# A change to a kernel

A Trainium2 kernel in Tile for eight cores. Each change is traced through the code before it is run; then its result is given, and at the end why.

## The inputs

From the reference program:

~~~python
kernel_name = 'mk_prb_d1_jaxref_r8_58ccf2'
~~~

The reference program's inputs, by name, type and shape, before any split over the cores:

~~~text
L0_attn_x: bfloat16 [2, 1024, 256]
L0_attn_W_q: bfloat16 [256, 256]
L0_attn_W_k: bfloat16 [256, 64]
L0_attn_W_v: bfloat16 [256, 64]
L0_attn_W_o: bfloat16 [256, 256]
L0_ffn_Wr: bfloat16 [256, 8]
L0_ffn_Wg: bfloat16 [8, 256, 256]
L0_ffn_Wu: bfloat16 [8, 256, 256]
L0_ffn_Wd: bfloat16 [8, 256, 256]
~~~

## The kernel

This version passes the check below.

~~~python
import math
import ml_dtypes
import numpy as np
import concourse.bass as bass
from concourse import mybir
BF = mybir.dt.bfloat16
F32 = mybir.dt.float32
ACT = mybir.ActivationFunctionType
ALU = mybir.AluOpType
AX = mybir.AxisListType
S = 1024
D = 256
NH = 16
NKV = 4
HD = 16
NE = 8
LIMIT = 7.0
EPS = 1e-5
def input_shard_spec():
    return {"L0_attn_x": ("core_a", None, None)}
def rope_tables():
    pos = np.arange(S, dtype=np.float64)
    half = HD // 2
    freq = 1.0 / 10000.0 ** (np.arange(half) / half)
    ang = pos[None, :] * freq[:, None]
    c = np.repeat(np.cos(ang), 2, axis=0)
    s = np.repeat(np.sin(ang), 2, axis=0)
    csk = np.tile(np.concatenate([c, s], 0), (4, 1))
    cos = np.tile(c, (8, 1))
    sin = np.tile(s, (8, 1))
    csk2 = np.concatenate([csk, csk], 1).astype(ml_dtypes.bfloat16)
    cs = np.stack([cos, sin], 1).astype(ml_dtypes.bfloat16)
    return csk2, cs
def kernel(tc, ins, outs):
    nc = tc.nc
    x_d = ins["L0_attn_x"]
    out_d = outs[0]
    csk_np, cs_np = rope_tables()
    csk_d = nc.inline_tensor(csk_np, name="rope_k")
    cs_d = nc.inline_tensor(cs_np, name="rope_q")
    id_d = nc.inline_tensor(np.eye(128).astype(ml_dtypes.bfloat16), name="ident128")
    from contextlib import ExitStack
    with ExitStack() as st:
        const = st.enter_context(tc.sbuf_pool(name="const", bufs=1))
        work = st.enter_context(tc.sbuf_pool(name="work", bufs=2))
        epool = st.enter_context(tc.sbuf_pool(name="epool", bufs=4))
        ps = st.enter_context(tc.psum_pool(name="ps", bufs=1))
        def sc_tile(dt=F32, shape=None):
            return ps.tile(shape or [128, 2, 512], dt, tag="sc", bufs=3, name="sc")
        def ff_tile(shape, dt=F32):
            return ps.tile(shape, dt, tag="ff", bufs=1, name="ff")
        pid = nc.sync.partition_id()
        x_sb = const.tile([128, 8, D], BF, name="x_sb")
        offs = [nc.sync.snap(((pid + b) % 4) * 256) for b in range(4)]
        for b in range(4):
            nc.sync.dma_start(
                out=x_sb[:, 2 * b:2 * b + 2, :],
                in_=x_d[0, bass.ds(offs[b], 256), :].rearrange("(t p) d -> p t d", p=128))
        csk = const.tile([128, S], BF, name="csk")
        cs = const.tile([128, 2, 256], BF, name="cs")
        nc.sync.dma_start(out=cs[:], in_=cs_d[:, :, bass.ds(offs[0], 256)])
        nc.sync.dma_start(out=csk[:], in_=csk_d[:, bass.ds(offs[0], S)])
        wq = const.tile([128, 2, D], BF, name="wq")
        wk = const.tile([128, 2, 64], BF, name="wk")
        wv = const.tile([128, 2, 64], BF, name="wv")
        wr = const.tile([128, 2, NE], BF, name="wr")
        wo = const.tile([128, 2, D], BF, name="wo")
        ident = const.tile([128, 128], BF, name="ident")
        kp = "(k p) n -> p k n"
        nc.scalar.dma_start(out=wq[:], in_=ins["L0_attn_W_q"].rearrange(kp, p=128))
        nc.scalar.dma_start(out=wk[:], in_=ins["L0_attn_W_k"].rearrange(kp, p=128))
        nc.scalar.dma_start(out=ident[:], in_=id_d[:, :])
        nc.scalar.dma_start(out=wv[:], in_=ins["L0_attn_W_v"].rearrange(kp, p=128))
        nc.scalar.dma_start(out=wr[:], in_=ins["L0_ffn_Wr"].rearrange(kp, p=128))
        wg = const.tile([128, NE, 2, D], BF, name="wg")
        wu = const.tile([128, NE, 2, D], BF, name="wu")
        wd = const.tile([128, NE, 2, D], BF, name="wd")
        for e0 in range(0, NE, 2):
            for w, nm in ((wg, "L0_ffn_Wg"), (wu, "L0_ffn_Wu")):
                nc.sync.dma_start(out=w[:, e0:e0 + 2], in_=ins[nm][e0:e0 + 2].rearrange("e (k p) n -> p e k n", p=128))
        nc.sync.dma_start(out=wd[:], in_=ins["L0_ffn_Wd"].rearrange("e (k p) n -> p e k n", p=128))
        nc.sync.dma_start(out=wo[:], in_=ins["L0_attn_W_o"].rearrange(kp, p=128))
        eps_t = const.tile([128, 1], F32, name="eps_t")
        nc.vector.memset(eps_t[:], EPS)
        ones = const.tile([128, 128], BF, name="ones")
        nc.vector.memset(ones[:], 1.0)
        vaug = const.tile([128, 8, NKV, HD + 1], BF, name="vaug")
        nc.vector.memset(vaug[:], 1.0)
        wqa = const.tile([128, 2, NH, 2, HD], BF, name="wqa")
        wqb = const.tile([128, 2, NH, 2, HD], BF, name="wqb")
        wq_h = wq[:].rearrange("p k (h d) -> p (k h) d", d=HD)
        wqa_v = wqa[:].rearrange("p k h u d -> p (k h) u d")
        wqb_v = wqb[:].rearrange("p k h u (i two) -> p (k h) u i two", two=2)
        wq_p = wq[:].rearrange("p k (h i two) -> p (k h) i two", two=2, i=8)
        for u in range(2):
            nc.gpsimd.tensor_copy(out=wqa_v[:, :, u, :], in_=wq_h)
            nc.gpsimd.tensor_scalar(out=wqb_v[:, :, u, :, 0], in0=wq_p[:, :, :, 1], scalar1=-1.0, scalar2=0.0, op0=ALU.mult, op1=ALU.add)
            nc.gpsimd.tensor_copy(out=wqb_v[:, :, u, :, 1], in_=wq_p[:, :, :, 0])
        wkx = const.tile([128, 2, NKV, 2, HD], BF, name="wkx")
        wk_h = wk[:].rearrange("p k (h d) -> p (k h) d", d=HD)
        wkx_v = wkx[:].rearrange("p k h u d -> p (k h) u d")
        wkx_p = wkx[:].rearrange("p k h u (i two) -> p (k h) u i two", two=2)
        wk_p = wk[:].rearrange("p k (h i two) -> p (k h) i two", two=2, i=8)
        nc.vector.tensor_copy(out=wkx_v[:, :, 0, :], in_=wk_h)
        nc.vector.tensor_scalar(out=wkx_p[:, :, 1, :, 0], in0=wk_p[:, :, :, 1], scalar1=-1.0, scalar2=None, op0=ALU.mult)
        nc.vector.tensor_copy(out=wkx_p[:, :, 1, :, 1], in_=wk_p[:, :, :, 0])
        stats = const.tile([128, 8, 6], F32, name="stats")
        mv = const.tile([128, 8, 2], F32, name="mv")
        rstd = const.tile([128, 8], F32, name="rstd")
        nmr = const.tile([128, 8], F32, name="nmr")
        xn = const.tile([128, 8, D], BF, name="xn")
        xnT = const.tile([128, 2, S], BF, name="xnT")
        xT = const.tile([128, 2, 256], BF, name="xT")
        def ln_block(b):
            t0, t1 = 2 * b, 2 * b + 2
            for t in range(t0, t1):
                nc.vector.bn_stats(out=stats[:, t, :], in_=x_sb[:, t, :])
            for t in range(t0, t1):
                nc.vector.bn_aggr(out=mv[:, t, :], in_=stats[:, t, :])
            nc.scalar.activation(rstd[:, t0:t1], mv[:, t0:t1, 1], ACT.Sqrt, bias=eps_t[:], scale=1.0)
            nc.vector.reciprocal(rstd[:, t0:t1], rstd[:, t0:t1])
            nc.vector.scalar_tensor_tensor(nmr[:, t0:t1], mv[:, t0:t1, 0], -1.0, rstd[:, t0:t1], ALU.mult, ALU.mult)
            nc.vector.tensor_scalar(out=xn[:, t0, :], in0=x_sb[:, t0, :], scalar1=rstd[:, t0:t0 + 1], scalar2=nmr[:, t0:t0 + 1], op0=ALU.mult, op1=ALU.add)
            nc.scalar.activation(xn[:, t0 + 1, :], x_sb[:, t0 + 1, :], ACT.Identity, bias=nmr[:, t0 + 1:t0 + 2], scale=rstd[:, t0 + 1:t0 + 2])
        def transposes(dst, src, tiles):
            n = len(tiles)
            pt = sc_tile(BF, [128, 2, n, 128])
            for k in range(2):
                for j, t in enumerate(tiles):
                    nc.tensor.transpose(pt[:, k, j, :], src[:, t, k * 128:(k + 1) * 128], ident[:])
            nc.vector.tensor_copy(out=dst, in_=pt[:].rearrange("p k t c -> p k (t c)"))
        kk = const.tile([128, S], BF, name="kk")
        def kproj(c0, n):
            pk = sc_tile(F32, [128, n])
            for k in range(2):
                nc.tensor.matmul(pk[:], wkx[:, k].rearrange("p h u d -> p (h u d)"), xnT[:, k, c0:c0 + n], start=(k == 0), stop=(k == 1))
            nc.vector.tensor_tensor(kk[:, c0:c0 + n], pk[:], csk[:, c0:c0 + n], ALU.mult)
        def vproj(t0, n):
            pv = sc_tile(F32, [128, n, 64])
            for t in range(n):
                for k in range(2):
                    nc.tensor.matmul(pv[:, t, :], xnT[:, k, (t0 + t) * 128:(t0 + t + 1) * 128], wv[:, k, :], start=(k == 0), stop=(k == 1))
            nc.vector.tensor_copy(out=vaug[:, t0:t0 + n, :, 0:HD], in_=pv[:].rearrange("p t (g d) -> p t g d", d=HD))
        qq = const.tile([128, 4, 256], BF, name="qq")
        qa = const.tile([128, 4, 256], BF, name="qa")
        qb = const.tile([128, 4, 256], BF, name="qb")
        def qproj():
            for wsrc, dst, ci in ((wqa, qa, 0), (wqb, qb, 1)):
                pq = sc_tile(F32, [128, 4, 256])
                for rep in range(4):
                    for k in range(2):
                        nc.tensor.matmul(pq[:, rep, :], wsrc[:, k, rep * 4:rep * 4 + 4].rearrange("p h u d -> p (h u d)"), xnT[:, k, 0:256], start=(k == 0), stop=(k == 1))
                nc.vector.tensor_tensor(dst[:], pq[:], cs[:, ci, :].unsqueeze(1).to_broadcast([128, 4, 256]), ALU.mult)
            nc.vector.tensor_tensor(qq[:], qa[:], qb[:], ALU.add)
        ln_block(0)
        transposes(xnT[:, :, 0:256], xn, [0, 1])
        kproj(0, 256)
        qproj()
        for b in range(1, 4):
            ln_block(b)
        for b in range(1, 4):
            transposes(xnT[:, :, 256 * b:256 * b + 256], xn, [2 * b, 2 * b + 1])
            kproj(256 * b, 256)
        vproj(0, 8)
        transposes(xT[:], x_sb, [0, 1])
        prt = ff_tile([128, 3, NE])
        for t in range(2):
            for k in range(2):
                nc.tensor.matmul(prt[:, t, :], xT[:, k, t * 128:(t + 1) * 128], wr[:, k, :], start=(k == 0), stop=(k == 1))
        for k in range(2):
            nc.tensor.matmul(prt[:, 2, :], ones[:], wr[:, k, :], start=(k == 0), stop=(k == 1))
        rt = const.tile([128, 3, NE], F32, name="rt")
        nc.vector.tensor_copy(out=rt[:], in_=prt[:])
        lg = const.tile([128, 2, NE], F32, name="lg")
        mx = const.tile([128, 2, 8], F32, name="mx")
        negm = const.tile([128, 2], F32, name="negm")
        for t in range(2):
            nc.vector.tensor_scalar(out=negm[:, t:t + 1], in0=mv[:, t, 0:1], scalar1=-1.0, scalar2=None, op0=ALU.mult)
            nc.vector.scalar_tensor_tensor(lg[:, t, :], rt[:, 2, :], negm[:, t:t + 1], rt[:, t, :], ALU.mult, ALU.add)
            nc.vector.tensor_scalar(out=lg[:, t, :], in0=lg[:, t, :], scalar1=rstd[:, t:t + 1], scalar2=None, op0=ALU.mult)
            nc.vector.max(out=mx[:, t, :], in_=lg[:, t, :])
        ex = const.tile([128, 2, NE], F32, name="ex")
        msk = const.tile([128, 2, NE], F32, name="msk")
        nm1 = const.tile([128, 2], F32, name="nm1")
        den2 = const.tile([128, 2], F32, name="den2")
        wgt = const.tile([128, 2, NE], BF, name="wgt")
        nc.vector.tensor_scalar(out=nm1[:], in0=mx[:, :, 0], scalar1=-1.0, scalar2=None, op0=ALU.mult)
        for t in range(2):
            nc.scalar.activation(ex[:, t, :], lg[:, t, :], ACT.Exp, bias=nm1[:, t:t + 1], scale=1.0)
            nc.vector.scalar_tensor_tensor(msk[:, t, :], lg[:, t, :], mx[:, t, 1:2], ex[:, t, :], ALU.is_ge, ALU.mult)
        nc.vector.tensor_reduce(out=den2[:], in_=msk[:], axis=AX.X, op=ALU.add)
        nc.vector.reciprocal(den2[:], den2[:])
        nc.vector.tensor_tensor(wgt[:], msk[:], den2[:].unsqueeze(2).to_broadcast([128, 2, NE]), ALU.mult)
        wbc = const.tile([128, NE, 256], BF, name="wbc")
        for e0 in range(0, NE, 4):
            pw = sc_tile(F32, [128, 4, 256])
            for e in range(4):
                for t in range(2):
                    nc.tensor.matmul(pw[:, e, t * 128:(t + 1) * 128], wgt[:, t, e0 + e:e0 + e + 1].to_broadcast([128, 128]), ident[:], start=True, stop=True)
            nc.vector.tensor_scalar(out=wbc[:, e0:e0 + 4, :], in0=pw[:], scalar1=0.5, scalar2=None, op0=ALU.mult)
        act_t = const.tile([128, 2, NE, 2, 128], BF, name="act_t")
        fin = const.tile([128, 2, D], BF, name="fin")
        attn = const.tile([128, 2, NH, HD], BF, name="attn")
        def ffn_piece(h, e):
            gu = ff_tile([128, 2, 2, 128])
            for m, w in enumerate((wg, wu)):
                for c in range(2):
                    for k in range(2):
                        nc.tensor.matmul(gu[:, m, c, :], w[:, e, k, c * 128:(c + 1) * 128], xnT[:, k, h * 128:(h + 1) * 128], start=(k == 0), stop=(k == 1))
            g = work.tile([128, 2, 128], BF, tag="g", bufs=3, name="g")
            u = work.tile([128, 2, 128], BF, tag="u", bufs=3, name="u")
            nc.vector.tensor_copy(out=g[:], in_=gu[:, 0])
            nc.vector.tensor_tensor(u[:], gu[:, 1], wbc[:, e, h * 128:(h + 1) * 128].unsqueeze(1).to_broadcast([128, 2, 128]), ALU.mult)
            t = work.tile([128, 2, 128], F32, tag="t", bufs=3, name="t")
            nc.scalar.activation(t[:], g[:], ACT.Tanh, scale=0.5)
            a = work.tile([128, 2, 128], BF, tag="a", bufs=3, name="a")
            nc.vector.scalar_tensor_tensor(a[:], t[:], 1.0, g[:], ALU.add, ALU.mult)
            nc.vector.tensor_scalar(out=a[:], in0=a[:], scalar1=2 * LIMIT, scalar2=-2 * LIMIT, op0=ALU.min, op1=ALU.max)
            nc.gpsimd.tensor_tensor(act_t[:, h, e], a[:], u[:], ALU.mult)
        def down(h):
            o = ff_tile([128, D])
            for e in range(NE):
                for c in range(2):
                    nc.tensor.matmul(o[:], act_t[:, h, e, c, :], wd[:, e, c, :], start=(e == 0 and c == 0), stop=False)
            return o
        def scores(h, kt):
            bufs = [sc_tile(), sc_tile()]
            for g in range(4):
                p0 = 32 * g
                nc.tensor.matmul(bufs[g // 2][:, g % 2, :], kk[p0:p0 + 32, kt * 128:(kt + 1) * 128], qq[p0:p0 + 32, :, h * 128:(h + 1) * 128], start=True, stop=True)
            return bufs
        def expo(sc):
            e = epool.tile([128, 2, 4, 128], BF, tag="e", name="e")
            nc.scalar.activation(e[:].rearrange("p g r q -> p (g r q)"), sc[:].rearrange("p g q -> p (g q)"), ACT.Exp, scale=0.25)
            return e
        def av_step(av, e, kt, pair):
            for gi in range(2):
                g = 2 * pair + gi
                for rep in range(4):
                    hd = rep * 4 + g
                    nc.tensor.matmul(av[:, hd, :], e[:, gi, rep, :], vaug[:, kt, g, :], start=(kt == 0 and pair == 0 and gi == 0 and rep == 0), stop=(kt == 7), skip_group_check=True)
        def attn_norm(h, av):
            rec = work.tile([128, NH], F32, tag="rec", name="rec")
            nc.vector.reciprocal(rec[:], av[:, :, HD])
            nc.vector.tensor_tensor(attn[:, h], av[:, :, 0:HD], rec[:].unsqueeze(2).to_broadcast([128, NH, HD]), ALU.mult)
        def attn_out(h, o):
            pt = sc_tile(BF, [128, 2, 128])
            av_flat = attn[:, h].rearrange("p n d -> p (n d)")
            for k in range(2):
                nc.tensor.transpose(pt[:, k, :], av_flat[:, k * 128:(k + 1) * 128], ident[:])
            aT = work.tile([128, 2, 128], BF, tag="aT", name="aT")
            nc.vector.tensor_copy(out=aT[:], in_=pt[:])
            for k in range(2):
                nc.tensor.matmul(o[:], aT[:, k, :], wo[:, k, :], start=False, stop=(k == 1))
            nc.vector.tensor_tensor(fin[:, h, :], o[:], x_sb[:, h, :], ALU.add)
        for h in range(2):
            av = ps.tile([128, NH, HD + 1], F32, tag="av", bufs=1, name="av")
            nxt = scores(h, 0)
            for kt in range(8):
                cur = nxt
                es = [expo(cur[0]), expo(cur[1])]
                if kt < 7:
                    nxt = scores(h, kt + 1)
                for p in range(2):
                    av_step(av, es[p], kt, p)
                ffn_piece(h, kt)
            o = down(h)
            attn_norm(h, av)
            attn_out(h, o)
        every = const.tile([128, 8, 2, D], BF, name="every")
        with tc.collective(replica_groups=[list(range(8))], shared_outs=[every[:]], sems=1) as cc:
            (recv,) = cc.sems
            cc.remote_dma_broadcast_einops(every[:].rearrange("p r t d -> p r (t d)"), fin[:].rearrange("p t d -> p (t d)"), remote_sem=recv, repeat="R p f -> S p R f")
            cc.wait_inc(recv, 16, acquire=[every[:]])
        nc.sync.dma_start(out=out_d.rearrange("b (r t p) d -> p (b r) t d", p=128, t=2), in_=every[:])
~~~

## The check

Each version is built for the chip and then run in the instruction-level simulator with its race detector on. The run must end, and the outputs must be finite and agree with the reference within bounds. A version can fail by a data race, a semaphore race, a deadlock, NaN or inf, wrong values, a read of memory that it has not written, or a refusal by the build. The simulator fills memory that was never written with NaN and refuses most reads of bytes that still belong to an earlier tile. Tile gives a tile its slot at its first write; tiles of one tag take their slots in the order in which the code first writes them, while other ready work may be reordered; a deadlock over slots is found when the kernel is built.

## Change 1, to the kernel above

~~~diff
--- before.py
+++ after.py
@@ -42,24 +42,27 @@
     from contextlib import ExitStack
     with ExitStack() as st:
         const = st.enter_context(tc.sbuf_pool(name="const", bufs=1))
-        work = st.enter_context(tc.sbuf_pool(name="work", bufs=2))
-        epool = st.enter_context(tc.sbuf_pool(name="epool", bufs=4))
+        work = st.enter_context(tc.sbuf_pool(name="work", bufs=3))
+        epool = st.enter_context(tc.sbuf_pool(name="epool", bufs=8))
         ps = st.enter_context(tc.psum_pool(name="ps", bufs=1))
-        def sc_tile(dt=F32, shape=None):
-            return ps.tile(shape or [128, 2, 512], dt, tag="sc", bufs=3, name="sc")
-        def ff_tile(shape, dt=F32):
-            return ps.tile(shape, dt, tag="ff", bufs=1, name="ff")
+        count = [0]
+        def bank(b, shape, dt=F32):
+            count[0] += 1
+            return ps.tile(shape, dt, offset=2048 * b, name="ps%d" % count[0])
+        x_sb = const.tile([128, 8, D], BF, name="x_sb")
+        cs = const.tile([128, 2, 256], BF, name="cs")
+        csk = const.tile([128, S], BF, name="csk")
         pid = nc.sync.partition_id()
-        x_sb = const.tile([128, 8, D], BF, name="x_sb")
-        offs = [nc.sync.snap(((pid + b) % 4) * 256) for b in range(4)]
-        for b in range(4):
-            nc.sync.dma_start(
-                out=x_sb[:, 2 * b:2 * b + 2, :],
-                in_=x_d[0, bass.ds(offs[b], 256), :].rearrange("(t p) d -> p t d", p=128))
-        csk = const.tile([128, S], BF, name="csk")
-        cs = const.tile([128, 2, 256], BF, name="cs")
-        nc.sync.dma_start(out=cs[:], in_=cs_d[:, :, bass.ds(offs[0], 256)])
-        nc.sync.dma_start(out=csk[:], in_=csk_d[:, bass.ds(offs[0], S)])
+        off = nc.sync.snap((pid % 4) * 256)
+        def load_x(b, o):
+            nc.sync.dma_start(out=x_sb[:, 2 * b:2 * b + 2, :], in_=x_d[0, bass.ds(o, 256), :].rearrange("(t p) d -> p t d", p=128))
+        load_x(0, off)
+        offs = [off] + [nc.sync.snap(((pid + b) % 4) * 256) for b in range(1, 4)]
+        load_x(1, offs[1])
+        nc.sync.dma_start(out=cs[:], in_=cs_d[:, :, bass.ds(off, 256)])
+        nc.sync.dma_start(out=csk[:], in_=csk_d[:, bass.ds(off, S)])
+        load_x(2, offs[2])
+        load_x(3, offs[3])
         wq = const.tile([128, 2, D], BF, name="wq")
         wk = const.tile([128, 2, 64], BF, name="wk")
         wv = const.tile([128, 2, 64], BF, name="wv")
@@ -75,35 +78,17 @@
         wg = const.tile([128, NE, 2, D], BF, name="wg")
         wu = const.tile([128, NE, 2, D], BF, name="wu")
         wd = const.tile([128, NE, 2, D], BF, name="wd")
+        ek = "e (k p) n -> p e k n"
         for e0 in range(0, NE, 2):
-            for w, nm in ((wg, "L0_ffn_Wg"), (wu, "L0_ffn_Wu")):
-                nc.sync.dma_start(out=w[:, e0:e0 + 2], in_=ins[nm][e0:e0 + 2].rearrange("e (k p) n -> p e k n", p=128))
-        nc.sync.dma_start(out=wd[:], in_=ins["L0_ffn_Wd"].rearrange("e (k p) n -> p e k n", p=128))
+            for w, nm in ((wg, "L0_ffn_Wg"), (wu, "L0_ffn_Wu"), (wd, "L0_ffn_Wd")):
+                nc.sync.dma_start(out=w[:, e0:e0 + 2], in_=ins[nm][e0:e0 + 2].rearrange(ek, p=128))
         nc.sync.dma_start(out=wo[:], in_=ins["L0_attn_W_o"].rearrange(kp, p=128))
         eps_t = const.tile([128, 1], F32, name="eps_t")
-        nc.vector.memset(eps_t[:], EPS)
         ones = const.tile([128, 128], BF, name="ones")
-        nc.vector.memset(ones[:], 1.0)
         vaug = const.tile([128, 8, NKV, HD + 1], BF, name="vaug")
-        nc.vector.memset(vaug[:], 1.0)
         wqa = const.tile([128, 2, NH, 2, HD], BF, name="wqa")
         wqb = const.tile([128, 2, NH, 2, HD], BF, name="wqb")
-        wq_h = wq[:].rearrange("p k (h d) -> p (k h) d", d=HD)
-        wqa_v = wqa[:].rearrange("p k h u d -> p (k h) u d")
-        wqb_v = wqb[:].rearrange("p k h u (i two) -> p (k h) u i two", two=2)
-        wq_p = wq[:].rearrange("p k (h i two) -> p (k h) i two", two=2, i=8)
-        for u in range(2):
-            nc.gpsimd.tensor_copy(out=wqa_v[:, :, u, :], in_=wq_h)
-            nc.gpsimd.tensor_scalar(out=wqb_v[:, :, u, :, 0], in0=wq_p[:, :, :, 1], scalar1=-1.0, scalar2=0.0, op0=ALU.mult, op1=ALU.add)
-            nc.gpsimd.tensor_copy(out=wqb_v[:, :, u, :, 1], in_=wq_p[:, :, :, 0])
         wkx = const.tile([128, 2, NKV, 2, HD], BF, name="wkx")
-        wk_h = wk[:].rearrange("p k (h d) -> p (k h) d", d=HD)
-        wkx_v = wkx[:].rearrange("p k h u d -> p (k h) u d")
-        wkx_p = wkx[:].rearrange("p k h u (i two) -> p (k h) u i two", two=2)
-        wk_p = wk[:].rearrange("p k (h i two) -> p (k h) i two", two=2, i=8)
-        nc.vector.tensor_copy(out=wkx_v[:, :, 0, :], in_=wk_h)
-        nc.vector.tensor_scalar(out=wkx_p[:, :, 1, :, 0], in0=wk_p[:, :, :, 1], scalar1=-1.0, scalar2=None, op0=ALU.mult)
-        nc.vector.tensor_copy(out=wkx_p[:, :, 1, :, 1], in_=wk_p[:, :, :, 0])
         stats = const.tile([128, 8, 6], F32, name="stats")
         mv = const.tile([128, 8, 2], F32, name="mv")
         rstd = const.tile([128, 8], F32, name="rstd")
@@ -111,120 +96,154 @@
         xn = const.tile([128, 8, D], BF, name="xn")
         xnT = const.tile([128, 2, S], BF, name="xnT")
         xT = const.tile([128, 2, 256], BF, name="xT")
-        def ln_block(b):
-            t0, t1 = 2 * b, 2 * b + 2
-            for t in range(t0, t1):
-                nc.vector.bn_stats(out=stats[:, t, :], in_=x_sb[:, t, :])
-            for t in range(t0, t1):
-                nc.vector.bn_aggr(out=mv[:, t, :], in_=stats[:, t, :])
+        kk = const.tile([128, S], BF, name="kk")
+        qq = const.tile([128, 4, 256], BF, name="qq")
+        lg = const.tile([128, 2, NE], F32, name="lg")
+        wgt = const.tile([128, 2, NE], BF, name="wgt")
+        wbc = const.tile([128, NE, 256], BF, name="wbc")
+        act_t = const.tile([128, 2, NE, 2, 128], BF, name="act_t")
+        fin = const.tile([128, 2, D], BF, name="fin")
+        attn = const.tile([128, 2, NH, HD], BF, name="attn")
+        every = const.tile([128, 2, 8, D], BF, name="every")
+        def prep_weights():
+            nc.gpsimd.memset(eps_t[:], EPS)
+            nc.gpsimd.memset(ones[:], 1.0)
+            nc.gpsimd.memset(vaug[:, :, :, HD:HD + 1], 1.0)
+            wqa_v = wqa[:].rearrange("p k h u d -> p (k h) u d")
+            wq_h = wq[:].rearrange("p k (h d) -> p (k h) d", d=HD).unsqueeze(2).to_broadcast([128, 2 * NH, 2, HD])
+            nc.scalar.copy(out=wqa_v, in_=wq_h)
+            wqb_v = wqb[:].rearrange("p k h u (i two) -> p (k h) u i two", two=2)
+            wq_p = wq[:].rearrange("p k (h i two) -> p (k h) i two", two=2, i=8)
+            for u in range(2):
+                nc.gpsimd.tensor_copy(out=wqb_v[:, :, u, :, 1], in_=wq_p[:, :, :, 0])
+                nc.vector.tensor_scalar(out=wqb_v[:, :, u, :, 0], in0=wq_p[:, :, :, 1], scalar1=-1.0, scalar2=None, op0=ALU.mult)
+            wkx_v = wkx[:].rearrange("p k h u d -> p (k h) u d")
+            wkx_p = wkx[:].rearrange("p k h u (i two) -> p (k h) u i two", two=2)
+            wk_h = wk[:].rearrange("p k (h d) -> p (k h) d", d=HD)
+            wk_p = wk[:].rearrange("p k (h i two) -> p (k h) i two", two=2, i=8)
+            nc.vector.tensor_copy(out=wkx_v[:, :, 0, :], in_=wk_h)
+            nc.vector.tensor_scalar(out=wkx_p[:, :, 1, :, 0], in0=wk_p[:, :, :, 1], scalar1=-1.0, scalar2=None, op0=ALU.mult)
+            nc.vector.tensor_copy(out=wkx_p[:, :, 1, :, 1], in_=wk_p[:, :, :, 0])
+        def ln_stats(t):
+            nc.vector.bn_stats(out=stats[:, t, :], in_=x_sb[:, t, :])
+        def ln_aggr(t):
+            nc.vector.bn_aggr(out=mv[:, t, :], in_=stats[:, t, :])
+        def ln_sqrt(t0, t1):
             nc.scalar.activation(rstd[:, t0:t1], mv[:, t0:t1, 1], ACT.Sqrt, bias=eps_t[:], scale=1.0)
+        def ln_rstd(t0, t1):
             nc.vector.reciprocal(rstd[:, t0:t1], rstd[:, t0:t1])
             nc.vector.scalar_tensor_tensor(nmr[:, t0:t1], mv[:, t0:t1, 0], -1.0, rstd[:, t0:t1], ALU.mult, ALU.mult)
-            nc.vector.tensor_scalar(out=xn[:, t0, :], in0=x_sb[:, t0, :], scalar1=rstd[:, t0:t0 + 1], scalar2=nmr[:, t0:t0 + 1], op0=ALU.mult, op1=ALU.add)
-            nc.scalar.activation(xn[:, t0 + 1, :], x_sb[:, t0 + 1, :], ACT.Identity, bias=nmr[:, t0 + 1:t0 + 2], scale=rstd[:, t0 + 1:t0 + 2])
-        def transposes(dst, src, tiles):
+        def ln_norm(eng, t):
+            if eng is nc.scalar:
+                eng.activation(xn[:, t, :], x_sb[:, t, :], ACT.Identity, bias=nmr[:, t:t + 1], scale=rstd[:, t:t + 1])
+            else:
+                eng.tensor_scalar(out=xn[:, t, :], in0=x_sb[:, t, :], scalar1=rstd[:, t:t + 1], scalar2=nmr[:, t:t + 1], op0=ALU.mult, op1=ALU.add)
+        def transposes(b, dst, src, tiles, eng):
             n = len(tiles)
-            pt = sc_tile(BF, [128, 2, n, 128])
-            for k in range(2):
-                for j, t in enumerate(tiles):
+            pt = bank(b, [128, 2, n, 128], BF)
+            for j, t in enumerate(tiles):
+                for k in range(2):
                     nc.tensor.transpose(pt[:, k, j, :], src[:, t, k * 128:(k + 1) * 128], ident[:])
-            nc.vector.tensor_copy(out=dst, in_=pt[:].rearrange("p k t c -> p k (t c)"))
-        kk = const.tile([128, S], BF, name="kk")
-        def kproj(c0, n):
-            pk = sc_tile(F32, [128, n])
+            view = pt[:].rearrange("p k t c -> p k (t c)")
+            if eng is nc.scalar:
+                eng.copy(out=dst, in_=view)
+            else:
+                eng.tensor_copy(out=dst, in_=view)
+        def kproj(b, c0, n):
+            pk = bank(b, [128, n])
             for k in range(2):
                 nc.tensor.matmul(pk[:], wkx[:, k].rearrange("p h u d -> p (h u d)"), xnT[:, k, c0:c0 + n], start=(k == 0), stop=(k == 1))
-            nc.vector.tensor_tensor(kk[:, c0:c0 + n], pk[:], csk[:, c0:c0 + n], ALU.mult)
-        def vproj(t0, n):
-            pv = sc_tile(F32, [128, n, 64])
+            return lambda: nc.vector.tensor_tensor(kk[:, c0:c0 + n], pk[:], csk[:, c0:c0 + n], ALU.mult)
+        def vproj(b, t0, n):
+            pv = bank(b, [128, n, 64])
             for t in range(n):
                 for k in range(2):
                     nc.tensor.matmul(pv[:, t, :], xnT[:, k, (t0 + t) * 128:(t0 + t + 1) * 128], wv[:, k, :], start=(k == 0), stop=(k == 1))
-            nc.vector.tensor_copy(out=vaug[:, t0:t0 + n, :, 0:HD], in_=pv[:].rearrange("p t (g d) -> p t g d", d=HD))
-        qq = const.tile([128, 4, 256], BF, name="qq")
-        qa = const.tile([128, 4, 256], BF, name="qa")
-        qb = const.tile([128, 4, 256], BF, name="qb")
-        def qproj():
-            for wsrc, dst, ci in ((wqa, qa, 0), (wqb, qb, 1)):
-                pq = sc_tile(F32, [128, 4, 256])
-                for rep in range(4):
-                    for k in range(2):
-                        nc.tensor.matmul(pq[:, rep, :], wsrc[:, k, rep * 4:rep * 4 + 4].rearrange("p h u d -> p (h u d)"), xnT[:, k, 0:256], start=(k == 0), stop=(k == 1))
-                nc.vector.tensor_tensor(dst[:], pq[:], cs[:, ci, :].unsqueeze(1).to_broadcast([128, 4, 256]), ALU.mult)
-            nc.vector.tensor_tensor(qq[:], qa[:], qb[:], ALU.add)
-        ln_block(0)
-        transposes(xnT[:, :, 0:256], xn, [0, 1])
-        kproj(0, 256)
-        qproj()
-        for b in range(1, 4):
-            ln_block(b)
-        for b in range(1, 4):
-            transposes(xnT[:, :, 256 * b:256 * b + 256], xn, [2 * b, 2 * b + 1])
-            kproj(256 * b, 256)
-        vproj(0, 8)
-        transposes(xT[:], x_sb, [0, 1])
-        prt = ff_tile([128, 3, NE])
-        for t in range(2):
+            return lambda: nc.scalar.copy(out=vaug[:, t0:t0 + n, :, 0:HD], in_=pv[:].rearrange("p t (g d) -> p t g d", d=HD))
+        def qproj(b, h, second):
+            pq = bank(b, [128, 4, 128])
+            src = wqb if second else wqa
+            for rep in range(4):
+                for k in range(2):
+                    lhsT = src[:, k, rep * 4:rep * 4 + 4].rearrange("p h u d -> p (h u d)")
+                    nc.tensor.matmul(pq[:, rep, :], lhsT, xnT[:, k, h * 128:(h + 1) * 128], start=(k == 0), stop=(k == 1))
+            q = work.tile([128, 4, 128], BF, tag="q%d" % second, bufs=2, name="q%d" % second)
+            tab = cs[:, 1 if second else 0, h * 128:(h + 1) * 128].unsqueeze(1).to_broadcast([128, 4, 128])
+            return q, lambda: nc.vector.tensor_tensor(q[:], pq[:], tab, ALU.mult)
+        def qadd(h, qa, qb):
+            nc.vector.tensor_tensor(qq[:, :, h * 128:(h + 1) * 128], qa[:], qb[:], ALU.add)
+        def router_logits(b):
+            prt = bank(b, [128, 3, NE])
+            for t in range(2):
+                for k in range(2):
+                    nc.tensor.matmul(prt[:, t, :], xT[:, k, t * 128:(t + 1) * 128], wr[:, k, :], start=(k == 0), stop=(k == 1))
             for k in range(2):
-                nc.tensor.matmul(prt[:, t, :], xT[:, k, t * 128:(t + 1) * 128], wr[:, k, :], start=(k == 0), stop=(k == 1))
-        for k in range(2):
-            nc.tensor.matmul(prt[:, 2, :], ones[:], wr[:, k, :], start=(k == 0), stop=(k == 1))
-        rt = const.tile([128, 3, NE], F32, name="rt")
-        nc.vector.tensor_copy(out=rt[:], in_=prt[:])
-        lg = const.tile([128, 2, NE], F32, name="lg")
-        mx = const.tile([128, 2, 8], F32, name="mx")
-        negm = const.tile([128, 2], F32, name="negm")
-        for t in range(2):
-            nc.vector.tensor_scalar(out=negm[:, t:t + 1], in0=mv[:, t, 0:1], scalar1=-1.0, scalar2=None, op0=ALU.mult)
-            nc.vector.scalar_tensor_tensor(lg[:, t, :], rt[:, 2, :], negm[:, t:t + 1], rt[:, t, :], ALU.mult, ALU.add)
-            nc.vector.tensor_scalar(out=lg[:, t, :], in0=lg[:, t, :], scalar1=rstd[:, t:t + 1], scalar2=None, op0=ALU.mult)
-            nc.vector.max(out=mx[:, t, :], in_=lg[:, t, :])
-        ex = const.tile([128, 2, NE], F32, name="ex")
-        msk = const.tile([128, 2, NE], F32, name="msk")
-        nm1 = const.tile([128, 2], F32, name="nm1")
-        den2 = const.tile([128, 2], F32, name="den2")
-        wgt = const.tile([128, 2, NE], BF, name="wgt")
-        nc.vector.tensor_scalar(out=nm1[:], in0=mx[:, :, 0], scalar1=-1.0, scalar2=None, op0=ALU.mult)
-        for t in range(2):
-            nc.scalar.activation(ex[:, t, :], lg[:, t, :], ACT.Exp, bias=nm1[:, t:t + 1], scale=1.0)
-            nc.vector.scalar_tensor_tensor(msk[:, t, :], lg[:, t, :], mx[:, t, 1:2], ex[:, t, :], ALU.is_ge, ALU.mult)
-        nc.vector.tensor_reduce(out=den2[:], in_=msk[:], axis=AX.X, op=ALU.add)
-        nc.vector.reciprocal(den2[:], den2[:])
-        nc.vector.tensor_tensor(wgt[:], msk[:], den2[:].unsqueeze(2).to_broadcast([128, 2, NE]), ALU.mult)
-        wbc = const.tile([128, NE, 256], BF, name="wbc")
-        for e0 in range(0, NE, 4):
-            pw = sc_tile(F32, [128, 4, 256])
-            for e in range(4):
+                nc.tensor.matmul(prt[:, 2, :], ones[:], wr[:, k, :], start=(k == 0), stop=(k == 1))
+            rt = const.tile([128, 3, NE], F32, name="rt")
+            mx = const.tile([128, 2, 8], F32, name="mx")
+            negm = const.tile([128, 2], F32, name="negm")
+            nm1 = const.tile([128, 2], F32, name="nm1")
+            nc.vector.tensor_copy(out=rt[:], in_=prt[:])
+            nc.vector.tensor_scalar(out=negm[:], in0=mv[:, 0:2, 0], scalar1=-1.0, scalar2=None, op0=ALU.mult)
+            for t in range(2):
+                nc.vector.scalar_tensor_tensor(lg[:, t, :], rt[:, 2, :], negm[:, t:t + 1], rt[:, t, :], ALU.mult, ALU.add)
+            nc.vector.tensor_tensor(lg[:], lg[:], rstd[:, 0:2].unsqueeze(2).to_broadcast([128, 2, NE]), ALU.mult)
+            for t in range(2):
+                nc.vector.max(out=mx[:, t, :], in_=lg[:, t, :])
+            nc.vector.tensor_scalar(out=nm1[:], in0=mx[:, :, 0], scalar1=-1.0, scalar2=None, op0=ALU.mult)
+            return mx, nm1
+        def router_exp(nm1):
+            ex = const.tile([128, 2, NE], F32, name="ex")
+            for t in range(2):
+                nc.scalar.activation(ex[:, t, :], lg[:, t, :], ACT.Exp, bias=nm1[:, t:t + 1], scale=1.0)
+            return ex
+        def router_weights(mx, ex):
+            msk = const.tile([128, 2, NE], F32, name="msk")
+            den2 = const.tile([128, 2], F32, name="den2")
+            for t in range(2):
+                nc.vector.scalar_tensor_tensor(msk[:, t, :], lg[:, t, :], mx[:, t, 1:2], ex[:, t, :], ALU.is_ge, ALU.mult)
+            nc.vector.tensor_reduce(out=den2[:], in_=msk[:], axis=AX.X, op=ALU.add)
+            nc.vector.reciprocal(den2[:], den2[:])
+            nc.vector.tensor_tensor(wgt[:], msk[:], den2[:].unsqueeze(2).to_broadcast([128, 2, NE]), ALU.mult)
+        def w_broadcast(b, e0):
+            pw = bank(b, [128, 2, 256])
+            for e in range(2):
                 for t in range(2):
                     nc.tensor.matmul(pw[:, e, t * 128:(t + 1) * 128], wgt[:, t, e0 + e:e0 + e + 1].to_broadcast([128, 128]), ident[:], start=True, stop=True)
-            nc.vector.tensor_scalar(out=wbc[:, e0:e0 + 4, :], in0=pw[:], scalar1=0.5, scalar2=None, op0=ALU.mult)
-        act_t = const.tile([128, 2, NE, 2, 128], BF, name="act_t")
-        fin = const.tile([128, 2, D], BF, name="fin")
-        attn = const.tile([128, 2, NH, HD], BF, name="attn")
-        def ffn_piece(h, e):
-            gu = ff_tile([128, 2, 2, 128])
+            nc.vector.tensor_scalar(out=wbc[:, e0:e0 + 2, :], in0=pw[:], scalar1=0.5, scalar2=None, op0=ALU.mult)
+        def ffn_mm(p):
+            h, e = divmod(p, NE)
+            gu = bank(7, [128, 2, 2, 128])
             for m, w in enumerate((wg, wu)):
                 for c in range(2):
                     for k in range(2):
                         nc.tensor.matmul(gu[:, m, c, :], w[:, e, k, c * 128:(c + 1) * 128], xnT[:, k, h * 128:(h + 1) * 128], start=(k == 0), stop=(k == 1))
-            g = work.tile([128, 2, 128], BF, tag="g", bufs=3, name="g")
-            u = work.tile([128, 2, 128], BF, tag="u", bufs=3, name="u")
-            nc.vector.tensor_copy(out=g[:], in_=gu[:, 0])
-            nc.vector.tensor_tensor(u[:], gu[:, 1], wbc[:, e, h * 128:(h + 1) * 128].unsqueeze(1).to_broadcast([128, 2, 128]), ALU.mult)
-            t = work.tile([128, 2, 128], F32, tag="t", bufs=3, name="t")
-            nc.scalar.activation(t[:], g[:], ACT.Tanh, scale=0.5)
-            a = work.tile([128, 2, 128], BF, tag="a", bufs=3, name="a")
-            nc.vector.scalar_tensor_tensor(a[:], t[:], 1.0, g[:], ALU.add, ALU.mult)
+            return gu
+        def ffn_evac(p, gu):
+            g = work.tile([128, 2, 2, 128], BF, tag="gu", name="gu_sb")
+            nc.vector.tensor_copy(out=g[:], in_=gu[:])
+            return g
+        def ffn_tanh(g):
+            t = work.tile([128, 2, 128], F32, tag="t", name="t")
+            nc.scalar.activation(t[:], g[:, 0], ACT.Tanh, scale=0.5)
+            return t
+        def ffn_post(p, g, t, eng):
+            h, e = divmod(p, NE)
+            a = work.tile([128, 2, 128], BF, tag="a", name="a")
+            nc.vector.scalar_tensor_tensor(a[:], t[:], 1.0, g[:, 0], ALU.add, ALU.mult)
             nc.vector.tensor_scalar(out=a[:], in0=a[:], scalar1=2 * LIMIT, scalar2=-2 * LIMIT, op0=ALU.min, op1=ALU.max)
-            nc.gpsimd.tensor_tensor(act_t[:, h, e], a[:], u[:], ALU.mult)
-        def down(h):
-            o = ff_tile([128, D])
-            for e in range(NE):
-                for c in range(2):
-                    nc.tensor.matmul(o[:], act_t[:, h, e, c, :], wd[:, e, c, :], start=(e == 0 and c == 0), stop=False)
-            return o
-        def scores(h, kt):
-            bufs = [sc_tile(), sc_tile()]
+            uw = work.tile([128, 2, 128], BF, tag="uw", name="uw")
+            wb = wbc[:, e, h * 128:(h + 1) * 128].unsqueeze(1).to_broadcast([128, 2, 128])
+            eng.tensor_tensor(uw[:], g[:, 1], wb, ALU.mult)
+            eng.tensor_tensor(act_t[:, h, e], a[:], uw[:], ALU.mult)
+        DS = D - HD
+        def down(p, o):
+            h, e = divmod(p, NE)
+            for c in range(2):
+                nc.tensor.matmul(o, act_t[:, h, e, c, :], wd[:, e, c, 0:DS], start=False, stop=True, skip_group_check=True)
+        def scores(s):
+            h, kt = divmod(s, 8)
+            bufs = [bank(2 * ((2 * s + j) % 3), [128, 2, 512]) for j in range(2)]
             for g in range(4):
                 p0 = 32 * g
                 nc.tensor.matmul(bufs[g // 2][:, g % 2, :], kk[p0:p0 + 32, kt * 128:(kt + 1) * 128], qq[p0:p0 + 32, :, h * 128:(h + 1) * 128], start=True, stop=True)
@@ -233,43 +252,160 @@
             e = epool.tile([128, 2, 4, 128], BF, tag="e", name="e")
             nc.scalar.activation(e[:].rearrange("p g r q -> p (g r q)"), sc[:].rearrange("p g q -> p (g q)"), ACT.Exp, scale=0.25)
             return e
-        def av_step(av, e, kt, pair):
+        def av_step(step, e, av):
+            kt, pair = divmod(step % 16, 2)
             for gi in range(2):
                 g = 2 * pair + gi
                 for rep in range(4):
                     hd = rep * 4 + g
-                    nc.tensor.matmul(av[:, hd, :], e[:, gi, rep, :], vaug[:, kt, g, :], start=(kt == 0 and pair == 0 and gi == 0 and rep == 0), stop=(kt == 7), skip_group_check=True)
+                    nc.tensor.matmul(av[:, hd * (HD + 1):(hd + 1) * (HD + 1)], e[:, gi, rep, :], vaug[:, kt, g, :], start=(step % 16 == 0 and gi == 0 and rep == 0), stop=True, skip_group_check=True)
+        NA = NH * (HD + 1)
         def attn_norm(h, av):
+            view = av[:, 0:NA].rearrange("p (n d) -> p n d", d=HD + 1)
             rec = work.tile([128, NH], F32, tag="rec", name="rec")
-            nc.vector.reciprocal(rec[:], av[:, :, HD])
-            nc.vector.tensor_tensor(attn[:, h], av[:, :, 0:HD], rec[:].unsqueeze(2).to_broadcast([128, NH, HD]), ALU.mult)
-        def attn_out(h, o):
-            pt = sc_tile(BF, [128, 2, 128])
-            av_flat = attn[:, h].rearrange("p n d -> p (n d)")
+            nc.vector.reciprocal(rec[:], view[:, :, HD])
+            nc.vector.tensor_tensor(attn[:, h], view[:, :, 0:HD], rec[:].unsqueeze(2).to_broadcast([128, NH, HD]), ALU.mult)
+        def attn_out(h, av, b1, b2):
+            o = av[:, NA:512]
+            def tail_columns():
+                o2 = bank(b2, [128, HD])
+                for e in range(NE):
+                    for c in range(2):
+                        nc.tensor.matmul(o2[:], act_t[:, h, e, c, :], wd[:, e, c, DS:D], start=(e == 0 and c == 0), stop=False)
+                return o2
+            o2 = tail_columns() if b1 != b2 else None
+            pt = bank(b1, [128, 2, 128], BF)
+            flat = attn[:, h].rearrange("p n d -> p (n d)")
             for k in range(2):
-                nc.tensor.transpose(pt[:, k, :], av_flat[:, k * 128:(k + 1) * 128], ident[:])
+                nc.tensor.transpose(pt[:, k, :], flat[:, k * 128:(k + 1) * 128], ident[:])
             aT = work.tile([128, 2, 128], BF, tag="aT", name="aT")
             nc.vector.tensor_copy(out=aT[:], in_=pt[:])
             for k in range(2):
-                nc.tensor.matmul(o[:], aT[:, k, :], wo[:, k, :], start=False, stop=(k == 1))
-            nc.vector.tensor_tensor(fin[:, h, :], o[:], x_sb[:, h, :], ALU.add)
-        for h in range(2):
-            av = ps.tile([128, NH, HD + 1], F32, tag="av", bufs=1, name="av")
-            nxt = scores(h, 0)
-            for kt in range(8):
-                cur = nxt
-                es = [expo(cur[0]), expo(cur[1])]
-                if kt < 7:
-                    nxt = scores(h, kt + 1)
-                for p in range(2):
-                    av_step(av, es[p], kt, p)
-                ffn_piece(h, kt)
-            o = down(h)
-            attn_norm(h, av)
-            attn_out(h, o)
-        every = const.tile([128, 8, 2, D], BF, name="every")
-        with tc.collective(replica_groups=[list(range(8))], shared_outs=[every[:]], sems=1) as cc:
-            (recv,) = cc.sems
-            cc.remote_dma_broadcast_einops(every[:].rearrange("p r t d -> p r (t d)"), fin[:].rearrange("p t d -> p (t d)"), remote_sem=recv, repeat="R p f -> S p R f")
-            cc.wait_inc(recv, 16, acquire=[every[:]])
-        nc.sync.dma_start(out=out_d.rearrange("b (r t p) d -> p (b r) t d", p=128, t=2), in_=every[:])
+                nc.tensor.matmul(o, aT[:, k, :], wo[:, k, 0:DS], start=False, stop=True, skip_group_check=True)
+            o2 = o2 or tail_columns()
+            for k in range(2):
+                nc.tensor.matmul(o2[:], aT[:, k, :], wo[:, k, DS:D], start=False, stop=(k == 1))
+            nc.vector.tensor_tensor(fin[:, h, 0:DS], o, x_sb[:, h, 0:DS], ALU.add)
+            nc.vector.tensor_tensor(fin[:, h, DS:D], o2[:], x_sb[:, h, DS:D], ALU.add)
+        def exchange(h):
+            with tc.collective(replica_groups=[list(range(8))], shared_outs=[every[:, h]], sems=1) as cc:
+                (recv,) = cc.sems
+                cc.remote_dma_broadcast_einops(every[:, h], fin[:, h], remote_sem=recv, repeat="R p f -> S p R f")
+                cc.wait_inc(recv, 16, acquire=[every[:, h]])
+            nc.sync.dma_start(out=out_d.rearrange("b (r t p) d -> t p (b r) d", p=128, t=2)[h], in_=every[:, h])
+        E = mybir.EngineType
+        with tc.manual_schedule(engines={E.PE, E.Activation, E.DVE, E.Pool}):
+            prep_weights()
+            ln_stats(0)
+            ln_aggr(0)
+            ln_sqrt(0, 1)
+            ln_stats(1)
+            ln_aggr(1)
+            ln_rstd(0, 1)
+            ln_norm(nc.vector, 0)
+            transposes(4, xnT[:, :, 0:128], xn, [0], nc.scalar)
+            ln_stats(2)
+            ln_stats(3)
+            k0 = kproj(5, 0, 128)
+            qa, qam = qproj(6, 0, 0)
+            qb, qbm = qproj(7, 0, 1)
+            ln_aggr(2)
+            ln_aggr(3)
+            ln_sqrt(1, 4)
+            k0()
+            qam()
+            ln_rstd(1, 4)
+            for t in range(1, 4):
+                ln_norm(nc.scalar, t)
+            qbm()
+            qadd(0, qa, qb)
+            sc = scores(0)
+            for t in range(4, 8):
+                ln_stats(t)
+            for t in range(4, 8):
+                ln_aggr(t)
+            ln_sqrt(4, 8)
+            ln_rstd(4, 8)
+            for t in range(4, 8):
+                ln_norm(nc.gpsimd, t)
+            transposes(4, xnT[:, :, 128:512], xn, [1, 2, 3], nc.vector)
+            km = kproj(5, 128, 384)
+            km()
+            es = {}
+            es[0] = expo(sc[0])
+            vm = vproj(6, 0, 4)
+            vm()
+            qa, qam = qproj(7, 1, 0)
+            qam()
+            qb, qbm = qproj(6, 1, 1)
+            qbm()
+            qadd(1, qa, qb)
+            es[1] = expo(sc[1])
+            sc = scores(1)
+            transposes(7, xT[:], x_sb, [0, 1], nc.vector)
+            transposes(6, xnT[:, :, 512:1024], xn, [4, 5, 6, 7], nc.vector)
+            mx, nm1 = router_logits(7)
+            km = kproj(7, 512, 512)
+            km()
+            ex = router_exp(nm1)
+            router_weights(mx, ex)
+            vm = vproj(6, 4, 4)
+            vm()
+            gu = ffn_mm(0)
+            g = ffn_evac(0, gu)
+            t = ffn_tanh(g)
+            pend = (0, g, t)
+            w_broadcast(6, 0)
+            w_broadcast(7, 2)
+            w_broadcast(6, 4)
+            w_broadcast(7, 6)
+            sched = {w: w + 1 for w in range(0, 8)}
+            sched.update({w: w for w in range(9, 16)})
+            av = None
+            done = 0
+            for w in range(0, 16):
+                if w > 0:
+                    es[2 * w] = expo(sc[0])
+                    if w == 8:
+                        av_step(15, es[15], av)
+                        attn_norm(0, av)
+                    elif w != 9:
+                        av_step(2 * w - 1, es[2 * w - 1], av)
+                p = sched.get(w)
+                gu = ffn_mm(p) if p is not None else None
+                if pend is not None:
+                    ffn_post(*pend, nc.gpsimd if pend[0] < 8 else nc.vector)
+                if w > 0:
+                    nsc = scores(w + 1) if w < 15 else None
+                    es[2 * w + 1] = expo(sc[1])
+                    sc = nsc
+                if w == 0:
+                    av = bank(6, [128, 512])
+                    av_step(0, es[0], av)
+                elif w == 8:
+                    attn_out(0, av, 7, 7)
+                    exchange(0)
+                elif w == 9:
+                    av = bank(6, [128, 512])
+                    for s_ in (16, 17, 18):
+                        av_step(s_, es[s_], av)
+                else:
+                    av_step(2 * w, es[2 * w], av)
+                if pend is not None and w != 8:
+                    down(pend[0], av[:, NA:512])
+                held = pend if w == 8 else None
+                if w == 9:
+                    down(8, av[:, NA:512])
+                if gu is not None:
+                    g = ffn_evac(p, gu)
+                    t = ffn_tanh(g)
+                    pend = (p, g, t)
+                else:
+                    pend = None
+            av_step(31, es[31], av)
+            if pend is not None:
+                ffn_post(*pend, nc.vector)
+                down(pend[0], av[:, NA:512])
+            attn_norm(1, av)
+            attn_out(1, av, 0, 2)
+            exchange(1)
~~~

### Trace

1. Hunks in order.
- Pools: `work` goes to 3 bufs and `epool` to 8. PSUM tags are replaced by `bank(b, ...)` at byte offset 2048*b.
- Loads of x, cs and csk are reordered. Expert weights load in pairs, `wd` included.
- Weight preparation moves into `prep_weights`; layernorm is split into steps on several engines.
- `kproj`, `vproj` and `qproj` return delayed evacuations. `qproj` is halved per h.
- Router and weight broadcast are split. The FFN is evacuated whole, and the down projection goes into columns 272 to 511 of the `av` bank, with a 16-column tail elsewhere.
- `every` becomes [128, 2, 8, D], with one exchange per h.
- Everything sits in `manual_schedule` for four engines, with a hand-written loop.

2. Loads. `off` is (pid % 4)*256 and `offs[1..3]` are the same rotation as before. `cs` reads at most columns 768 to 1023; `csk` at most 768 to 1791 of 2048. All four x blocks are loaded. The `wd` slices e0:e0+2 for 0, 2, 4, 6 cover eight experts.

3. Are all moved initial values written before use? `eps_t`, `ones` and the last column of `vaug` are memset on Pool. Columns 0:HD of `vaug` come from `vproj(6, 0, 4)` and `vproj(6, 4, 4)`. The `wqa` copy has shape [128, 32, 2, 16] on both sides. Both halves of `wqb` are written for both u, and `wkx` keeps its three writes. No byte is left unset.

4. Layernorm ranges. Token tile 0 uses range (0,1); 1 to 3 use (1,4), with stats for 1, 2, 3 emitted first; 4 to 7 use (4,8). Each `ln_norm` follows its `ln_rstd`. The Pool `tensor_scalar` reads and writes SBUF only, so its memory is legal. The router's `mv[:, 0:2]` and `rstd[:, 0:2]` exist by then.

5. PSUM sizes. Scores are [128,2,512] F32, 4096 bytes, at banks 0, 2 or 4, ending at bank 5. Largest others: `kproj(7,512,512)`, `qproj`, `gu`, `pw`, `av` and the four-tile bf16 transpose, 2048 bytes each. The 384-column kproj is 1536. Each matmul output stays within one bank.

6. Could a fixed bank be rewritten in program order ahead of its last reader, which could deadlock?
- Bank 4: transpose and copy, transpose and copy, then `scores(1)`.
- Bank 5: k0 evacuated by `k0()`, second kproj by `km()`, then `scores(1)`.
- Bank 6: qa read by `qam()`, vproj by `vm()`, second qb by `qbm()`, transpose copied, vproj evacuated, two `pw` read, then `av`.
- Bank 7: qb read by `qbm()`, qa of half 1 by `qam()`, xT copied, prt copied to `rt`, kproj evacuated, gu(0) evacuated, `pw` twice, then gu(1).
- `scores(1)` takes banks 4 and 0; bank 0's reader `es[0]` has been emitted.
Every reader precedes the next writer.

7. Score rotation in the loop. At w=1, `es[2]` reads bank 4, then `scores(2)` writes banks 2 and 4; bank 2 was read by `es[1]`. `es[3]` then reads bank 0, which `scores(2)` does not touch. At w=7, `scores(8)` takes (16%3, 17%3) = (1, 2), banks 2 and 4; their previous tiles, sc(6)[1] at bank 2 and sc(7)[0] at bank 4, were read by `es[13]` and `es[14]`. At w=14, `scores(15)` takes banks 0 and 2. At w=15 no scores are emitted and `es[31]` reads bank 2. The rotation is consistent.

8. AV steps. w=0 does step 0; w=1 steps 1 and 2; w=7 steps 13 and 14; w=8 step 15 and the norm; w=9 steps 16, 17, 18; w=10 steps 19 and 20; w=15 steps 29 and 30; the tail 31. Each occurs once. At most about four exponent tiles are live, under 8.

9. FFN pieces. `sched` gives w=0..7 pieces 1 to 8, w=9..15 pieces 9 to 15, and piece 0 precedes the loop. Downs of 0 to 7 fall at w=0..7. Piece 8 is posted at w=8, its down is skipped there, and `down(8, ...)` runs at w=9 into the new `av`. Does clearing `pend` lose it? No; `act_t` holds it. Downs 9 to 14 run at w=10..15 and 15 in the tail. At most two or three `gu_sb` tiles live, against 3 slots.

10. Does the shared `av` bank accumulate correctly? Step 0's first matmul has start=True, and the Trainium skill's PSUM page says this clears the bits, not data, over the whole 2 KiB bank for written quadrants. M is 128, so all quadrants are cleared. At w=0 `av_step(0)` precedes `down(0)`; at w=9 step 16 precedes `down(8)`. The first down overwrites, later ones add, and no second start enters that bank. 16*17 = 272 and 512-272 = 240 = D-HD, so slices match.

11. Output. At w=8, bank 7 holds gu(8), already evacuated; `pt` is copied to `aT` before the tail tile takes bank 7. Tail columns read act_t 0 to 7, all posted. Then `fin` is written for 0:240 and 240:256. For h=1 bank 0 is `pt`, bank 2 is o2; `es[30]` and `es[31]` have read them. The line `o2 = o2 or tail_columns()` tests a tile's truth; no printed line makes it false.

12. Same-bank engine conflicts: `attn_norm(0)` reads bank 6 on Vector while PE may issue `scores(9)` into banks 0 and 2. The next PE write to bank 6 is the `wo` matmul, which needs `aT`, and that needs `attn`. The new `av` overlaps the old, whose last read is the `fin` add. The dependency chain orders them.

13. Arithmetic. The up value is now rounded to bf16 before multiplying by `wbc`; gate, tanh, clamp and 0.5 are unchanged. That is one extra bf16 rounding, small beside the other bf16 stages.

14. Exchange. `every[:, h]` is [128, 8, D], `fin[:, h]` is [128, D], fitting "R p f -> S p R f". The output view "t p (b r) d"[h] is [128, 8, D]. Each exchange opens its own `cc.sems` and waits for 16, as one broadcast from each of eight cores did. Second-exchange arrivals go to other bytes of `every`. If the wait sits on Pool, pieces from 8 on use Vector, and PE, ACT and DVE progress does not need Pool. The collective's internal readiness lines are not printed.

15. Forecast: no fault follows from the printed lines. The riskiest new access is the down projection accumulating beside `av` in bank 6. It is closed by the start on step 0 and step 16 preceding every down. Residual risk lies in the collective inside the manual schedule and the semaphores of two exchanges. The version is expected to pass.

Verdict before the run: it passes the check (chance of passing: 75 in 100).

### Result

The version passed the check.

## Why change 1 passed

A near version deadlocked:

~~~text
concourse.bass_interp.DeadlockException: Deadlock detected!
Tile ps50_803 (needed by I-804, InstMatmult from kernel.py::277) is waiting for a slot of tag 'offset=14336 bytes=2048 bufs=1 align_bytes=32' of pool 'ps' (bufs=1); all of that tag's slots are held by ps49_786.
If the tiles on a line above must be live at the same time, raise bufs= for their tag or give some of them another tag.
If tiles on the same bytes must be live at the same time, give one of them other bytes, for example with offset= or a larger ring window.
Core 0, ins I-805, InstMatmult from kernel.py::277 deadlocked waiting for instruction I-804, InstMatmult from kernel.py::277 to start in instruction I-805
[cut]
~~~

From that version to this one:

~~~diff
--- before.py
+++ after.py
@@ -268,8 +268,11 @@
         def attn_out(h, av, b1, b2):
             o = av[:, NA:512]
-            o2 = bank(b2, [128, HD])
-            for e in range(NE):
-                for c in range(2):
-                    nc.tensor.matmul(o2[:], act_t[:, h, e, c, :], wd[:, e, c, DS:D], start=(e == 0 and c == 0), stop=False)
+            def tail_columns():
+                o2 = bank(b2, [128, HD])
+                for e in range(NE):
+                    for c in range(2):
+                        nc.tensor.matmul(o2[:], act_t[:, h, e, c, :], wd[:, e, c, DS:D], start=(e == 0 and c == 0), stop=False)
+                return o2
+            o2 = tail_columns() if b1 != b2 else None
             pt = bank(b1, [128, 2, 128], BF)
             flat = attn[:, h].rearrange("p n d -> p (n d)")
@@ -280,4 +283,5 @@
             for k in range(2):
                 nc.tensor.matmul(o, aT[:, k, :], wo[:, k, 0:DS], start=False, stop=True, skip_group_check=True)
+            o2 = o2 or tail_columns()
             for k in range(2):
                 nc.tensor.matmul(o2[:], aT[:, k, :], wo[:, k, DS:D], start=False, stop=(k == 1))
~~~

The weakest place is `attn_out(0, av, 7, 7)`, where the transpose tile `pt` and the tail tile `o2` share bank 7, byte 2048*7 = 14336, which has one slot.

In the near version `o2 = bank(b2, [128, HD])` and its matmuls came before `pt`. `o2` is last read by the add into `fin[:, h, DS:D]`. That add needs the last `wo` matmuls into `o2`, which need `aT`, which is copied from `pt`. So `pt` waited for a slot that could be freed only through `pt` itself.

The message says this: ps50_803 waits for the slot of `offset=14336`, held by ps49_786. Counted from the hunk header, the named source line is the transpose into `pt`. ps49 is therefore `o2`.

This version keeps the early order only `if b1 != b2`. Otherwise `o2 = o2 or tail_columns()` runs after `nc.vector.tensor_copy(out=aT[:], in_=pt[:])`, the last read of `pt`, so the slot is free at the first write of `o2`. For h=1 the banks are 0 and 2, and the early order is harmless.

The rule comes from the message and from the stated fact that a tile takes its slot at its first write.

On a chip. No chip run of this version is shown, and a pass in the simulator leaves that open.

The trace in hindsight. The forecast was right. Step 11 decided it: "`pt` is copied to `aT` before the tail tile takes bank 7". It named the protecting order but did not trace the cycle that the other order makes. Recounted, no step that the argument uses is false; only "Everything sits in `manual_schedule`" in step 1 says too much, since the loads are printed before `with tc.manual_schedule`.

Step 14 left the collective's internals open, with "If the wait sits on Pool". By default `cc.wait_inc` executes nothing and holds no engine. Step 11 also rested on a guess about the truth value of a tile; the pass fits it. The pass settles, for the simulator, the bf16 rounding of step 13 and the two exchanges.

To carry over. When two tiles are put on one fixed PSUM bank, check that the last reader of the first does not depend on the second, by data or by a fixed engine order; if it does, the second can be written, read and finished first, or one of them given another bank. The same function called with different banks needs the check once per call.
